# A change to a kernel

A Trainium2 kernel in raw Bass. Each change is traced through the code before it is run; then its result is given, and at the end why.

## The inputs

From the reference program:

~~~python
kernel_name = 'mk_decoder_preln_d4_seqx_r4_610c40'
~~~

The reference program's inputs, by name, type and shape:

~~~text
x: float32 [8, 256, 256]
ctx_1024: float32 [8, 256, 256]
mask_Bx1xSxS2_ik0: int32 [8, 1, 256, 256]
mask_Bx1xS2_ik0: int32 [8, 1, 256]
mask_BxS2_bk1: bool [8, 256]
L0_attn_in_proj_w: float32 [4864, 256]
L0_attn_in_proj_b: float32 [4864]
L0_attn_conv_w: float32 [2304, 4]
L0_attn_dt_bias: float32 [32]
L0_attn_A_log: float32 [32]
L0_attn_L: float32 [32, 15]
L0_attn_D: float32 [32]
L0_attn_norm_w: float32 [2048]
L0_attn_out_proj_w: float32 [256, 2048]
L0_attn_out_proj_b: float32 [256]
L0_xattn_Wq: float32 [256, 256]
L0_xattn_bq: float32 [256]
L0_xattn_Wk: float32 [256, 256]
L0_xattn_bk: float32 [256]
L0_xattn_Wv: float32 [256, 256]
L0_xattn_bv: float32 [256]
L0_xattn_Wo: float32 [256, 256]
L0_xattn_bo: float32 [256]
L0_ffn_gate_w: float32 [8, 256]
L0_ffn_gate_b: float32 [8]
L0_ffn_w1: float32 [8, 256, 256]
L0_ffn_b1: float32 [8, 256]
L0_ffn_w3: float32 [8, 256, 256]
L0_ffn_b3: float32 [8, 256]
L0_ffn_w2: float32 [8, 256, 256]
L0_ffn_b2: float32 [8, 256]
L0_ffn_ws1: float32 [512, 256]
L0_ffn_bs1: float32 [512]
L0_ffn_ws3: float32 [512, 256]
L0_ffn_bs3: float32 [512]
L0_ffn_ws2: float32 [256, 512]
L0_ffn_bs2: float32 [256]
L1_attn_Wq: float32 [256, 256]
L1_attn_Wk: float32 [256, 256]
L1_attn_Wv: float32 [256, 256]
L1_attn_Wo: float32 [256, 256]
L1_attn_bo: float32 [256]
L1_attn_w: float32 [16]
L1_attn_v: float32 [16]
L1_xattn_Wv: float32 [256, 256]
L1_xattn_Wk: float32 [256, 256]
L1_xattn_Wq: float32 [256, 256]
L1_xattn_Wo: float32 [256, 256]
L1_xattn_bo: float32 [256]
L1_ffn_w_gate: float32 [768, 256]
L1_ffn_w_up: float32 [768, 256]
L1_ffn_w_down: float32 [256, 768]
L2_attn_A: float32 [64]
L2_attn_B: float32 [64, 256]
L2_attn_C: float32 [256, 64]
L2_attn_D: float32 [256]
L2_attn_log_dt: float32 [256]
L2_ffn_switch_w: float32 [256, 8]
L2_ffn_switch_b: float32 [8]
L2_ffn_w1: float32 [8, 256, 1024]
L2_ffn_b1: float32 [8, 1024]
L2_ffn_w2: float32 [8, 1024, 256]
L2_ffn_b2: float32 [8, 256]
L3_attn_Wq: float32 [256, 256]
L3_attn_bq: float32 [256]
L3_attn_Wk: float32 [256, 256]
L3_attn_bk: float32 [256]
L3_attn_Wv: float32 [256, 256]
L3_attn_bv: float32 [256]
L3_attn_gamma: float32 [256]
L3_attn_beta: float32 [256]
L3_xattn_Wq: float32 [256, 512]
L3_xattn_Wkv: float32 [256, 1024]
L3_xattn_Wo: float32 [512, 256]
L3_xattn_ln_x_g: float32 [256]
L3_xattn_ln_x_b: float32 [256]
L3_xattn_ln_l_g: float32 [256]
L3_xattn_ln_l_b: float32 [256]
L3_xattn_ln_o_g: float32 [256]
L3_xattn_ln_o_b: float32 [256]
L3_ffn_gate_w: float32 [8, 256]
L3_ffn_we_gate: float32 [8, 256, 256]
L3_ffn_we_up: float32 [8, 256, 256]
L3_ffn_we_down: float32 [8, 256, 256]
L3_ffn_ws_gate: float32 [512, 256]
L3_ffn_ws_up: float32 [512, 256]
L3_ffn_ws_down: float32 [256, 512]
~~~

## The kernel

This version passes the check below. Parts that the changes do not touch are left out, as marked.

~~~python
from contextlib import ExitStack
import math
import numpy as np
import concourse.bass as bass
from concourse import mybir
P = 128
B, T, D = 8, 256, 256
N = B * T
NT = N // P
KD = D // P
TB = T // P
BLK = 512
NBLK = N // BLK
# ... lines 14 to 21 left out
ROWS = 8
# ... lines 23 to 26 left out
        self.nc, self.tag, self.ctx, self.by_name = nc, tag, ExitStack(), {}
# ... lines 28 to 37 left out
class Ring:
    def __init__(self, sig, name, bufs):
        self.filled, self.emptied, self.bufs = sig(name + "_filled"), sig(name + "_emptied"), bufs
        self.n_in = self.n_out = 0
    def claim(self, eng):
        if self.n_in >= len(self.bufs):
            eng.wait_ge(self.emptied, self.n_in - len(self.bufs) + 1)
        self.n_in += 1
        return self.bufs[(self.n_in - 1) % len(self.bufs)]
    def fill(self, ins):
        ins.then_inc(self.filled, 1)
    def take(self, eng):
        self.n_out += 1
        eng.wait_ge(self.filled, self.n_out)
        return self.bufs[(self.n_out - 1) % len(self.bufs)]
    def empty(self, ins):
        ins.then_inc(self.emptied, 1)
# ... lines 55 to 57 left out
    def link(self, ins):
        self.n += 1
        ins.then_inc(self.sem, 1)
        self.eng.wait_ge(self.sem, self.n)
class Core:
    def __init__(self, nc, ctx, dram):
        self.nc, self.dram = nc, dram
        sb = lambda name, shape, dt=F32: ctx.enter_context(nc.sbuf_tensor(name, shape, dt))
        self.x = sb("x_res", [P, NT, D])
        self.ctx = sb("ctx_tok", [P, NT, D])
        self.ctxT = sb("ctx_feat", [P, KD, N])
        self.xT = sb("x_feat", [P, KD, N])
        self.ident = sb("ident", [P, P])
        self.scattered = ctx.enter_context(nc.semaphore("rows_scattered"))
# ... lines 72 to 77 stand in the diff
    def tiles(self, stack, tag):
        return lambda name, shape, dt=F32: stack.enter_context(self.nc.sbuf_tensor(f"{tag}_{name}", shape, dt))
    def load(self, tag, pairs):
        nc, sig = self.nc, Signals(self.nc, tag)
        with nc.Block() as block:
            @block.sync
            def _(sp):
                for dst, src in pairs[0::2]:
                    sp.dma_start(dst, src).then_inc(sig("loaded_sp"), 16)
                sp.wait_ge(sig("loaded_sp"), 16 * len(pairs[0::2]))
            @block.scalar
            def _(act):
                for dst, src in pairs[1::2]:
                    act.dma_start(dst, src).then_inc(sig("loaded_act"), 16)
                if len(pairs) > 1:
                    act.wait_ge(sig("loaded_act"), 16 * len(pairs[1::2]))
        sig.clear()
        sig.close()
def transpose_tokens(c, tag, src, dstT):
    nc = c.nc
    sig = Signals(nc, tag)
# ... lines 99 to 116 left out
def normalise(c, tag, src, dst=None, dstT=None, gain=None, shift=None, eps=1e-5, loads=(), also=None):
    nc = c.nc
    sig = Signals(nc, tag)
    with ExitStack() as stack:
        sb = c.tiles(stack, tag)
# ... lines 122 to 126 left out
        with nc.Block() as block:
# ... lines 128 to 174 left out
            def _(act):
                if also is not None:
                    for n in range(NBLK):
                        for k in range(KD):
                            act.wait_ge(sig("also_turned"), KD * n + k + 1)
                            nc.scalar.activation(also[1][:, k, n * BLK:(n + 1) * BLK], c.banks[2 * n + k][:], ACT.Copy).then_inc(sig("also_taken"), 1)
                act.wait_ge(sig("var_eps"), 1)
                nc.scalar.activation(rstd[:, :, 1], rstd[:, :, 0], ACT.Sqrt).then_inc(sig("std"), 1)
                if dstT is not None:
                    for n in range(NBLK):
                        for k in range(KD):
                            act.wait_ge(sig("transposed"), KD * n + k + 1)
                            out, bank = dstT[:, k, n * BLK:(n + 1) * BLK], c.banks[2 * n + k]
                            if gain is None:
                                nc.scalar.activation(out, bank[:], ACT.Copy)
                            else:
# ... lines 191 to 197 stand in the diff
    UP, DOWN = KINDS * KD * F, F // P * D
    ROW = w[f"{tag}_w"].shape[2]
    act_fn = ACT.Silu if gated else ACT.Gelu_apprx_tanh
    NW, NX, W1 = 4, 10, D + 1
    with ExitStack() as stack:
        sb = c.tiles(stack, tag)
        xn = sb("xn", [P, top, NT, W1])
# ... lines 205 to 214 left out
        n_tiles, upto, before = sb("n_tiles", [P, R]), sb("upto", [P, R]), sb("before", [P, R])
# ... lines 216 to 224 left out
        xsT = [sb(f"xsT{i}", [P, KD, P]) for i in range(3)]
        gt = [sb(f"gt{i}", [P, M, P]) for i in range(2)] if gated else None
# ... lines 227 to 232 stand in the diff
            pairs += [(gate_b[:], w[f"{tag}_gate_b"].rearrange("(a n) -> a n", a=1).to_broadcast([P, R]))]
        if shared:
            s_up, s_down = sb("s_up", [P, KINDS, KD, shared]), sb("s_down", [P, SM, D])
            s_gt, s_lin = ([sb(f"{n}{i}", [P, BLK]) for i in range(2)] for n in ("s_gt", "s_lin"))
# ... lines 237 to 241 left out
        sig = Signals(nc, tag)
# ... lines 243 to 247 left out
        EARLY, MID, LATE = ([0, 1], [2], [3]) if shared else ([], [], [])
        FIRST = len(EARLY) * SM * KINDS
        MID_RISE = {2 + 2 * q: q for q in range(len(MID) * SM * KINDS)}
# ... lines 251 to 255 left out
        with nc.Block() as block:
            t_ring = Ring(sig, "t", c.banks[0:2])
            r_ring = Ring(sig, "r", c.banks[2:5])
# ... lines 259 to 269 left out
            def _(sp):
                for to, come_from in pairs:
                    sp.dma_start(to, come_from).then_inc(sig("loaded_sp"), 16)
                sp.wait_ge(sig("zeros"), 1)
                whole = xs_rows.rearrange("(p a) d -> p (a d)", p=P)
# ... lines 275 to 280 stand in the diff
                    if s >= NW:
                        sp.wait_ge(sig("fell"), s - NW + 1)
# ... lines 283 to 298 left out
            def _(pe):
                mm = nc.tensor.matmul
# ... lines 301 to 328 left out
                def rise(s):
                    pe.wait_ge(sig("xsT"), s + 1)
                    pe.wait_ge(sig(f"wt{s % NW}"), 16 * (s // NW + 1))
                    for q in range(KINDS * M):
                        kind, m = divmod(q, M)
# ... lines 334 to 338 left out
                        if q % 4 == 3:
                            r_ring.fill(last)
                def fall(s):
                    pe.wait_ge(sig("h"), M * (s + 1))
                    bank = y_ring.claim(pe)
# ... lines 344 to 349 stand in the diff
                        pe.wait_ge(sig("normed"), n + 1)
                        for k in range(KD):
                            bank = t_ring.claim(pe)
# ... lines 353 to 355 left out
                    if n:
                        pe.wait_ge(t_ring.emptied, KD * n)
                        for t in range(4 * n - 4, 4 * n):
                            for k in range(KD):
                                last = mm(logits[:, t, :], c.xT[:, k, t * P:(t + 1) * P], gate[:, k, :], start=(k == 0), stop=(k == KD - 1))
                last.then_inc(sig("logits"), 1)
# ... lines 362 to 367 stand in the diff
                for j in range(1, NT + 1):
                    last = mm(counts[:, j * R:], tri16[:, 1, :], flat[:, 0:(NT + 1 - j) * R], start=False, stop=(j == NT))
                last.then_inc(sig("counted"), 1)
                if shared:
                    rise_shared(0, range(1, SM))
                for q, n in enumerate(EARLY):
                    if q:
                        rise_shared(n)
# ... lines 376 to 381 stand in the diff
                        turn(s + 1)
                    rise(s)
                    if s in MID_RISE:
                        n, q = divmod(MID_RISE[s], SM * KINDS)
                        rise_unit(MID[n], *divmod(q, KINDS))
                    if s:
                        fall(s - 1)
                    if s in MID_FALL:
# ... lines 390 to 395 stand in the diff
            @block.scalar
            def _(act):
                a = nc.scalar.activation
                def rise_shared(q):
                    for m in range(SM):
# ... lines 401 to 408 left out
                        act.wait_ge(r_ring.emptied, r_ring.n_out)
# ... lines 410 to 413 left out
                def mid_unit(s):
                    q = MID_RISE[s]
                    m, kind = divmod(q, KINDS)
# ... lines 417 to 419 left out
                    act.wait_ge(r_ring.filled, at + 1)
                    act.wait_ge(r_ring.emptied, at)
                    to, fn = (s_gt, act_fn) if kind == 0 else (s_lin, ACT.Identity)
                    a(to[i % 2][:], r_ring.bufs[at % 3][:], fn, bias=s_b[:, kind, m % SM:m % SM + 1] if biases else 0.0).then_inc(r_ring.emptied, 1)
                    if kind == 1:
                        act.wait_ge(r_ring.emptied, at + 1)
# ... lines 426 to 428 left out
                for n in range(NBLK):
                    if 2 <= n + 1 < NBLK:
                        root(n + 1)
# ... lines 432 to 439 stand in the diff
                    bank = t_ring.take(act)
                    if s >= 3:
                        act.wait_ge(y_ring.filled, fall_in_y(s - 3) + 1)
                    t_ring.empty(a(xsT[s % 3][:], bank[:, 0:D].rearrange("p (k t) -> p k t", k=KD), ACT.Copy))
                    act.wait_ge(t_ring.emptied, t_ring.n_out)
# ... lines 445 to 447 left out
                for s in range(S):
                    if gated and s + 1 < S:
                        take_turned(s + 1)
                    if gated:
# ... lines 452 to 456 left out
                        if biases:
                            for m in range(M):
                                a(gt[s % 2][:, m, :], bank[:, m * P:(m + 1) * P], act_fn, bias=bias_of(s % NW, 0, m)).then_inc(sig("gt"), 1)
                        else:
                            a(gt[s % 2][:].rearrange("p m t -> p (m t)"), bank[:, 0:M * P], act_fn).then_inc(sig("gt"), M)
                        if s in MID_RISE:
                            mid_unit(s)
                    else:
                        for m in range(M):
                            if m % 4 == 0:
                                bank = r_ring.take(act)
                            if s >= 2 and m == 0:
                                act.wait_ge(y_ring.filled, s - 1)
                            a(h[s % 2][:, m, :], bank[:, m % 4 * P:(m % 4 + 1) * P], act_fn, bias=bias_of(s % NW, 0, m)).then_inc(sig("h"), 1)
# ... lines 471 to 477 stand in the diff
                    rise_shared(len(EARLY + MID) + q)
            @block.gpsimd
            def _(pool):
                nc.gpsimd.memset(zeros[:], 0.0).then_inc(sig("zeros"), 1)
                if top > 1:
                    for n in range(NBLK):
                        pool.wait_ge(sig("normed"), n + 1)
                        nc.gpsimd.tensor_copy(xn[:, 1, 4 * n:4 * n + 4, 0:D], xn[:, 0, 4 * n:4 * n + 4, 0:D]).then_inc(sig("copied"), 1)
                    pool.wait_ge(sig("copied"), NBLK)
# ... lines 487 to 510 left out
            def _(dve):
                ch = Chain(dve, sig("dve_chain"))
                v = nc.vector
                for n in range(NBLK + 1):
                    if n < NBLK:
                        ts = range(4 * n, 4 * n + 4)
# ... lines 517 to 532 left out
                v.tensor_copy(tri16[:], tri[:]).then_inc(sig("tri16"), 1)
                v.tensor_copy(xn[:, :, :, D:W1], row_ids[:].unsqueeze(3)).then_inc(sig("numbered"), 1)
# ... lines 535 to 540 stand in the diff
                else:
                    ch.link(v.tensor_copy(prob[:], logits))
                ch.link(v.tensor_reduce(best[:, 0, :], prob[:], AX.X, ALU.max))
                v.tensor_tensor(prob[:], prob[:], bc(best[:, 0, :]), ALU.subtract).then_inc(sig("centred"), 1)
# ... lines 545 to 593 left out
                def add_shared(n, js=range(4)):
# ... lines 595 to 597 left out
                    if biases and j == 3:
                        dve.wait_ge(y_ring.emptied, y_ring.n_out)
# ... lines 600 to 603 left out
                for q, n in enumerate(EARLY):
                    if q + 1 < len(EARLY):
# ... lines 606 to 615 stand in the diff
                if not gated:
                    take_turned(0)
                for s in range(S + 1):
                    if s < S:
                        if gated:
                            dve.wait_ge(sig("gt"), M * (s + 1))
                            if s >= 2:
                                dve.wait_ge(y_ring.filled, fall_in_y(s - 2) + 1)
# ... lines 624 to 635 left out
                    if s:
# ... lines 637 to 642 left out
                        if biases:
                            ins = v.tensor_tensor(ys[j % 4][:], bank, down_b(j % NW), ALU.add)
# ... lines 645 to 656 left out
                def combine(t):
                    dve.wait_ge(sig(f"loaded_back{t // 4}"), 16 * top)
# ... lines 659 to 667 left out
        sig.clear()
        sig.close()
# ... lines 670 to 676 stand in the diff
    nc, w = c.nc, c.dram
    NK, C = KT * P, H * DV
    causal = kind == "decay"
# ... lines 680 to 683 left out
    G = P // (rows * twins)
# ... lines 685 to 687 left out
    else:
        items = [(G * m + g, [(t, 0, NK)]) for m in range(H // G) for t in range(TB) for g in range(G)]
    n, S = len(items), len(items[0][1])
    W = sum(nk for _, _, nk in items[0][1])
# ... lines 692 to 701 stand in the diff
    turned = [(kind_, 0, i) for kind_, i in in_order if kind_ != "k"]
    for u in range(steps + LA):
        own = [("p", (u - LA) * G + d) for d in range(G)] if u >= LA else []
        turned += own[:G // 2] + [(kind_, r_, i) for r_, kind_, i in (units_at(u) if u < steps else []) if kind_ != "k"] + own[G // 2:]
    turn_index = {key: i for i, key in enumerate(turned)}
    n_emptied = {key: sum(by_dve(other) == by_dve(key) for other in turned[:i + 1]) for i, key in enumerate(turned)}
# ... lines 708 to 714 stand in the diff
        s_sb = [sb(f"s{i}", [P, W]) for i in range(NSB)]
        p_sb = [sb(f"p{i}", [P, W]) for i in range(NP)]
# ... lines 717 to 719 left out
        bias = [sb(f"bias{i}", [P, TB if kind == "pairs" else 1, NK]) for i in range(2)]
# ... lines 721 to 804 left out
        sig = Signals(nc, tag)
        with nc.Fori(0, B // ROWS) as turn:
            with nc.Block() as block:
# ... lines 808 to 810 left out
                t_emptied = lambda key: sig("t_emptied_dve" if by_dve(key) else "t_emptied_act")
                t_bank = lambda key: t_banks[turn_index[key] % 2]
# ... lines 813 to 819 stand in the diff
                    x_, c_ = xb[r % 2], cb[r % 2]
                    return (c_, i) if kind == "pairs" else (x_, i) if kind == "decay" else ((c_, i) if i < TB else (x_, i - TB))
# ... lines 822 to 825 left out
                def _(sp):
                    for r in range(ROWS if kind != "decay" else 0):
                        if r >= 2:
                            sp.wait_ge(sig("bias"), r - 1)
                        if kind == "pairs":
# ... lines 831 to 836 stand in the diff
                        i = turn_index[key]
                        if i >= 2:
                            pe.wait_ge(t_emptied(turned[i - 2]), n_emptied[turned[i - 2]])
                        return t_bank(key)
                    def project(r, what, i):
# ... lines 842 to 848 left out
                        if what == "k":
                            done = K_UNITS * r + i
                            if done:
                                pe.wait_ge(sig("k_taken"), done)
                            outs = r - 2 + (i >= K_EARLY)
# ... lines 854 to 860 stand in the diff
                                                            src[:, k, :], start=(k == 0), stop=(k == KD - 1))
# ... lines 862 to 868 stand in the diff
                            last.then_inc(t_filled, 1)
                    def output(r):
                        if r:
                            pe.wait_ge(sig("out_read"), r)
                        pe.wait_ge(sig("k_taken"), K_UNITS * min(ROWS, r + 2) + (K_EARLY if r + 2 < ROWS else 0))
# ... lines 874 to 893 left out
                    def transposes(j):
                        bank = claim(("p", j))
                        pe.wait_ge(sig("divided"), j + 1)
                        for b in range(W // P):
                            to = b if causal or twins == 1 else b % 2 * 2 + b // 2
                            last = nc.tensor.transpose(bank[:, to * P:(to + 1) * P], p_sb[j % NP][:, b * P:(b + 1) * P], c.ident[:])
                        last.then_inc(t_filled, 1)
                    def weigh(u):
# ... lines 902 to 906 left out
                        for kt in range(KT):
                            for d in range(G):
# ... lines 909 to 918 left out
                                last = nc.tensor.matmul(out, v[r % 2][:, kt, e * C + pair * DS:e * C + (pair + 1) * DS], come_from,
                                                        start=(e == 0 and kt == 0), stop=(e == twins - 1 and kt == KT - 1))
                        last.then_inc(sig("weighted"), 1)
                    pe.wait_ge(sig("sliced_x"), min(2, ROWS))
                    pe.wait_ge(sig("sliced_c"), min(2, ROWS))
                    for what, i in in_order:
                        project(0, what, i)
                    for u in range(-1, steps + LA + 1):
                        own = range((u - LA) * G, (u - LA + 1) * G) if LA <= u < steps + LA else []
                        for j in own[:G // 2]:
# ... lines 929 to 934 left out
                        if 0 <= u < steps:
# ... lines 936 to 942 stand in the diff
                            if step == 0:
# ... lines 944 to 949 stand in the diff
                    output(ROWS - 1)
                @block.scalar
                def _(act):
                    def slice_x(r):
                        nc.scalar.activation(xb[r % 2][:], c.xT[:, :, bass.ts(row_of(r), T)], ACT.Copy).then_inc(sig("sliced_x"), 1)
                    def take(key):
                        act.wait_ge(t_filled, turn_index[key] + 1)
                        return t_bank(key)
                    def project(r, what, i):
                        if what == "q":
                            bank = take(("q", r, i))
                            last = nc.scalar.activation(qT[r % 2][:, 2 * i:2 * i + 2, :], bank[:].rearrange("p (m t) -> p m t", m=2), ACT.Copy)
                        else:
# ... lines 963 to 969 stand in the diff
                        if r:
                            act.wait_ge(sig("projected"), r)
                        for t in range(n_cT):
                            part = cT[:] if n_cT == 1 else cT[:, :, t * P:(t + 1) * P]
                            nc.scalar.activation(part, acc[t][:].rearrange("p (k t) -> p k t", k=KC), ACT.Copy).then_inc(sig("cT"), 1)
                    def root(r):
                        if kind == "latent":
                            act.wait_ge(sig("var_eps"), r + 1)
                            nc.scalar.activation(rstd[:, :, 1], rstd[:, :, 0], ACT.Sqrt).then_inc(sig("std"), 1)
                    def exponent(g):
# ... lines 980 to 983 left out
                        for e, (t, at, nk) in enumerate(items[i][1]):
                            nc.scalar.activation(p_sb[g % NP][:, at:at + nk], s_sb[g % NSB][:, at:at + nk], ACT.Exp,
                                                 bias=nmax[r % 2][:, i, e:e + 1],
# ... lines 987 to 1019 left out
                def _(pool):
                    for r in range(ROWS):
                        for i, (h, segs) in enumerate(items):
                            g = r * n + i
                            pool.wait_ge(sig("reciprocal"), g + 1)
# ... lines 1025 to 1032 left out
                @block.vector
                def _(dve):
# ... lines 1035 to 1042 stand in the diff
                        dve.wait_ge(sig(f"mask{r % 2}"), 16 * (r // 2 + 1))
                        b_, m_ = bias[r % 2], mask[r % 2]
                        if kind == "pairs":
                            vec.tensor_scalar(b_[:], m_[:], 0.0, -1e20 * scale, ALU.is_equal, ALU.mult).then_inc(sig("bias"), 1)
                            dve.wait_ge(sig("bias"), r + 1)
                        if kind == "latent":
                            vec.memset(b_[:, :, T:NK], 0.0)
                            ch.link(vec.tensor_scalar(b_[:, :, 0:T], m_[:], 0.0, -1.0, ALU.not_equal, ALU.add))
                            vec.tensor_scalar(b_[:, :, 0:T], b_[:, :, 0:T], 3e38, None, ALU.mult).then_inc(sig("bias"), 1)
# ... lines 1052 to 1058 stand in the diff
                        else:
                            for e in range(2):
                                last = vec.tensor_scalar(kT[r % 2][:, e * MQ + m:e * MQ + m + 2, part * T:(part + 1) * T], feats,
                                                         twin[:, e:e + 1], None, ALU.mult)
                        last.then_inc(sig("k_taken"), 1)
                    def take_turned(j):
                        if j >= NPT:
                            dve.wait_ge(sig("weighted"), (j - NPT) // G + 1)
                        dve.wait_ge(t_filled, turn_index[("p", j)] + 1)
                        vec.tensor_copy(pT[j % NPT][:], t_bank(("p", j))[:, 0:W]).then_inc(sig("t_emptied_dve"), 1)
                    def scale_mask(g):
# ... lines 1070 to 1074 left out
                        if causal:
                            ins = vec.scalar_tensor_tensor(out=s[:], in0=bank[:, 0:W], scalar=1e-18, in1=rhat[:, items[i][0], :],
                                                           op0=ALU.max, op1=ALU.mult)
                        else:
                            ins = vec.scalar_tensor_tensor(out=s[:], in0=bank[:, 0:W], scalar=scale,
# ... lines 1080 to 1091 left out
                    def reciprocal(g):
                        r, i = divmod(g, n)
                        dve.wait_ge(sig("exp"), S * (g + 1))
                        rs = rsum[r % 2][:, i, :]
                        vec.reciprocal(rs, rs).then_inc(sig("reciprocal"), 1)
# ... lines 1097 to 1174 left out
def layer2_xattn(c):
    nc, w = c.nc, c.dram
    normalise(c, "n2x", c.x, dstT=c.xT)
    with ExitStack() as stack:
        sb = c.tiles(stack, "L2x")
        xb, cb, v = ([sb(f"{n}{i}", [P, TB, D]) for i in range(k)] for n, k in (("xb", 3), ("cb", 2), ("v", 3)))
        mask = [sb(f"mask{i}", [P, T], I32) for i in range(2)]
        bias = [sb(f"bias{i}", [P, T]) for i in range(2)]
# ... lines 1183 to 1185 left out
        sig = Signals(nc, "L2x")
        with nc.Fori(0, B // ROWS) as turn:
            with nc.Block() as block:
                s_ring = Ring(sig, "s", c.banks[0:3])
                t_ring = Ring(sig, "t", c.banks[3:5])
                o_ring = Ring(sig, "o", c.banks[5:8])
                row_of = lambda r: turn * ROWS + r
# ... lines 1193 to 1250 left out
                def _(dve):
# ... lines 1252 to 1261 left out
                    for i, (r, t) in enumerate(items):
# ... lines 1263 to 1265 left out
                            vec.tensor_copy(cb[r % 2][:], c.ctxT[:, :, bass.ts(row_of(r), T)]).then_inc(sig("sliced_c"), 1)
                            dve.wait_ge(sig(f"mask{r % 2}"), 16 * (r // 2 + 1))
                            vec.tensor_scalar(bias[r % 2][:], mask[r % 2][:], -1e9, None, ALU.mult).then_inc(sig("bias"), 1)
# ... lines 1269 to 1274 left out
                        dve.wait_ge(s_ring.emptied, i + 1)
# ... lines 1276 to 1283 left out
            sig.clear()
        sig.close()
# ... lines 1286 to 1300 stand in the diff
    MI = I // P
    UNITS = MI * NBLK
# ... lines 1303 to 1306 left out
    with ExitStack() as stack:
        sb = c.tiles(stack, "L1f")
# ... lines 1309 to 1320 left out
        def scale_of(ch, vec, t, factor=None):
# ... lines 1322 to 1333 left out
        def clip(ch, vec, a, low=True):
# ... lines 1335 to 1337 left out
        sig = Signals(nc, "L1f")
        with nc.Block() as block:
# ... lines 1340 to 1342 left out
            def pieces(n):
                outer, inner = (MI, KD) if n != "down" else (KD, MI)
# ... lines 1345 to 1537 left out
    L, S = 64, 64
# ... lines 1539 to 1543 left out
        sb = c.tiles(stack, "L2a")
# ... lines 1545 to 1604 left out
        sig = Signals(nc, "L2a")
# ... lines 1606 to 1674 left out
def layer3_attn(c):
    nc, w = c.nc, c.dram
    H, DH = 16, 16
    SHIFT = 0.21
    with ExitStack() as stack:
        sb = c.tiles(stack, "L3a")
        xn = sb("xn", [P, NT, D])
# ... lines 1682 to 1695 left out
        sig = Signals(nc, "L3a")
        with nc.Block() as block:
            qk_banks, v_bank, sum_bank, turned_bank, kv_bank, out_bank = c.banks[0:2], c.banks[2], c.banks[3], c.banks[4], c.banks[5], c.banks[6]
            @block.tensor
            def _(pe):
                mm = nc.tensor.matmul
# ... lines 1702 to 1851 left out
def layer0_xattn(c):
    nc, w = c.nc, c.dram
    H, DH, G = 16, 16, 4
    STEPS = H // G
    with ExitStack() as stack:
        sb = c.tiles(stack, "L0x")
# ... lines 1858 to 1862 left out
        xb, cb = ([sb(f"{n}{i}", [P, KD, T]) for i in range(2)] for n in ("xb", "cb"))
# ... lines 1864 to 1876 left out
        sig = Signals(nc, "L0x_z")
# ... lines 1878 to 1888 left out
        sig = Signals(nc, "L0x")
        with nc.Fori(0, B // ROWS) as turn:
            with nc.Block() as block:
# ... lines 1892 to 1894 left out
                row_of = lambda r: turn * ROWS + r
# ... lines 1896 to 1898 left out
                def _(pe):
                    mm = nc.tensor.matmul
# ... lines 1901 to 1978 left out
                def _(act):
# ... lines 1980 to 1985 left out
                    for r in range(ROWS):
# ... lines 1987 to 1989 left out
                        for m in range(KD):
                            part = bank[:, m * T:(m + 1) * T]
# ... lines 1992 to 2010 left out
                def _(pool):
                    tt = nc.gpsimd.tensor_tensor
                    def keys(r):
# ... lines 2014 to 2016 left out
                        for e in range(2):
                            own = lambda a: a.rearrange("p t (u e d) -> p t u e d", e=2, d=DH)[:, :, :, e, :]
# ... lines 2019 to 2023 left out
                def _(dve):
# ... lines 2025 to 2037 left out
                    def divide(r):
                        dve.wait_ge(sig("inverse"), KD * (r + 1))
                        dve.wait_ge(sig("weighted"), STEPS * (r + 1))
                        for t in range(TB):
                            ts = slice(t * P, (t + 1) * P)
# ... lines 2043 to 2088 left out
def layer0_attn(c):
    nc, w = c.nc, c.dram
    H, HD, DI, KC = 32, 64, 2048, 4
    MH = H * 16 // P
    MX = 18
    NPX, NPH = MX // 2, H // 2
    PAIRS = B * NPH
# ... lines 2096 to 2102 left out
    FIRST, LAST = -NPH, PAIRS + 6
# ... lines 2104 to 2124 left out
    with ExitStack() as stack:
        sb = c.tiles(stack, "L0a")
        wd = sb("wd", [P, 2, KD, MH * P])
        wout = sb("wout", [P, DI // P, D])
        norm = sb("norm", [P, DI // P])
# ... lines 2130 to 2149 left out
        pre, sp = sb("pre", [P, 2, MH, T]), sb("sp", [P, 2, MH, T])
# ... lines 2151 to 2165 left out
        sig = Signals(nc, "L0a_c")
# ... lines 2167 to 2183 left out
        sig = Signals(nc, "L0a")
        with nc.Block() as block:
# ... lines 2186 to 2215 left out
            def _(pe):
                mm, tp = nc.tensor.matmul, nc.tensor.transpose
                def claim(key):
                    i = index[key]
                    if i >= 3:
                        taken(pe, order[i - 3])
                    return bank_of(key)
# ... lines 2223 to 2245 left out
                def inner(rho, _):
# ... lines 2247 to 2311 left out
                def values(g):
# ... lines 2313 to 2322 left out
                    for t in range(TB):
                        ts = slice(t * P, (t + 1) * P)
                        for j in range(2):
                            mm(y_bank[j * HD:(j + 1) * HD, ts], of(j, t), e[:, j, ts], start=True, stop=False)
                        for j in range(2):
                            own = g % 2 * P + j * HD
# ... lines 2329 to 2343 left out
            def _(act):
                a = nc.scalar.activation
                def empty(ins, key):
                    ins.then_inc(emptied_by(key), 1)
# ... lines 2348 to 2369 left out
                def decays(rho, n):
# ... lines 2371 to 2377 left out
                    for j in range(2):
                        last = a(pre[:, i, m + j, :], bank[:, j * T:(j + 1) * T], ACT.Identity, bias=bd[:, i, m + j:m + j + 1],
                                 scale=lcol[:, m + j:m + j + 1] if i == 0 else 1.0)
# ... lines 2381 to 2491 left out
            def _(dve):
# ... lines 2493 to 2495 left out
                def empty(ins, key):
                    ins.then_inc(emptied_by(key), 1)
# ... lines 2498 to 2514 left out
                    empty(vec.tensor_tensor(far[g // 2 % 2][:], bank, rise[g // GRP % 2][:, g % GRP:g % GRP + 2, :], ALU.mult), ("F", g, 0))
# ... lines 2516 to 2526 left out
                def masked_rows(g):
# ... lines 2528 to 2530 left out
                    ins = vec.tensor_tensor(ru[g % 2][:], bank[:].rearrange("p (j t) -> p j t", j=2),
# ... lines 2532 to 2685 left out
    def experts(tag, gate, ups, down, biases=None, down_b=None):
# ... lines 2687 to 2788 left out
        sig = Signals(nc, "last")
# ... lines 2790 to 2800 left out
    dram = {k: nc.dram_tensor(f"in_{k}", v.shape, mybir.dt.from_np(v.dtype), kind="ExternalInput").ap()
            for k, v in arrays.items()}
# ... lines 2803 to 2807 left out
~~~

## The check

Each version is built for the chip and then run in the instruction-level simulator with its race detector on. The run must end, and the outputs must be finite and agree with the reference within bounds. A version can fail by a data race, a semaphore race, a deadlock, NaN or inf, wrong values, a read of memory that it has not written, or a refusal by the build. The simulator fills memory that was never written with NaN and refuses most reads of bytes that still belong to an earlier tile. The race detector takes semaphore waits and drains, with what follows from them, as order. Queue order serves between TensorE's matmuls and transposes, except in the row-tile case below; on another engine it does not order a compute instruction's write after an earlier compute instruction's read, whatever the distance. It also counts as data races, when nothing orders them, two engines on one PSUM bank and 32-partition quadrant, reads included; two matmuls from different row tiles of one tiling mode into one bank and quadrant; and two Pool instructions in which different Q7 cores both read or both write the same 16 partitions, the cores being counted from each operand's start partition. A wait on an engine's compute instruction covers its earlier compute instructions. Most reads of SBUF or PSUM bytes last written under another tensor's name are refused, padding included.

## Change 1, to the kernel above

~~~diff
--- before.py
+++ after.py
@@ -72,6 +72,8 @@
         self.returned = [ctx.enter_context(nc.semaphore(f"rows_returned{i}")) for i in range(4)]
         self.n_scattered, self.n_returned = 0, [0] * 4
         self.context_to_turn = False
+        self.kv_rows = nc.dram_tensor("context_keys_values", [B, P, 2 * KD * BLK], F32).ap()
+        self.kv_written = [ctx.enter_context(nc.semaphore(f"keys_values_written{i}")) for i in range(4)]
         self.xs_rows = nc.dram_tensor("rows_by_expert", [(2 * NT + 7) * P, D + 1], F32).ap()
         self.ys_rows = nc.dram_tensor("rows_by_token", [SPARE + 2 * N, D], F32).ap()
         self.banks = [ctx.enter_context(nc.psum_tensor(f"bank{i}", [P, BLK], F32)) for i in range(8)]
@@ -191,7 +193,7 @@
                                 nc.scalar.activation(out, bank[:], ACT.Identity, bias=shift[:, k:k + 1], scale=gain[:, k:k + 1])
         sig.clear()
     sig.close()
-def routed(c, tag, top, F, gated, biases, renorm=False, capacity=None, shared=0):
+def routed(c, tag, top, F, gated, biases, renorm=False, capacity=None, shared=0, context=None):
     nc, w = c.nc, c.dram
     R, M, KINDS, SM = 8, F // P, 1 + gated, shared // P
     S = top * NT + R - 1
@@ -227,6 +229,12 @@
         h = [sb(f"h{i}", [P, M, P]) for i in range(2)]
         ys = [sb(f"ys{i}", [P, D]) for i in range(4)]
         zeros = sb("zeros", [P, 8 * W1])
+        if context:
+            ctx_w, ctx_ln = sb("ctx_w", [P, 2, KD, BLK]), sb("ctx_ln", [P, 4, KD])
+            c_stats, c_mv, c_rstd = sb("c_stats", [P, NT, 6]), sb("c_mv", [P, NT, 2]), sb("c_rstd", [P, NT, 3])
+            staged = [zeros[:, i * BLK:(i + 1) * BLK] for i in range(4)]
+        IN_FRONT, CTX_ITEMS = (14, 8 * NBLK) if context else (0, 0)
+        T_FIRST = KD * NBLK * (2 if context else 1)
         pairs = [(gate[:], w[f"{tag}_gate"]), (iota[:], w["iota64"][:, 0:S]), (tri[:], w["tri_strict_ones"]),
                  (row_ids[:], w["row_ids"][:, 0:top, :]), (spare_ids[:], w["spare_ids"][:, 0:S])]
         if biases:
@@ -275,6 +283,10 @@
                 for q in range(0, S, 8):
                     n = min(8, S - q)
                     sp.dma_start(whole[:, q * W1:(q + n) * W1], zeros[:, 0:n * W1]).then_inc(sig("cleared"), 16)
+                if context:
+                    sp.dma_start(ctx_ln[:], w[f"{context}_ln"]).then_inc(sig("ctx_w"), 16)
+                    sp.dma_start(ctx_w[:, 0], w[f"{context}_wk"]).then_inc(sig("ctx_w"), 16)
+                    sp.dma_start(ctx_w[:, 1], w[f"{context}_wv"]).then_inc(sig("ctx_w"), 16)
                 sp.wait_ge(sig("owner"), 1)
                 for s in range(S):
                     e = sp.value_load(owner_i[0:1, s:s + 1], min_val=0, max_val=R - 1)
@@ -344,6 +356,27 @@
                     for m in range(M):
                         last = mm(bank, h[s % 2][:, m, :], falling(s % NW, m), start=(m == 0), stop=(m == M - 1))
                     y_ring.fill(last)
+                def turn_context(n):
+                    pe.wait_ge(sig("c_normed"), n + 1)
+                    for k in range(KD):
+                        bank = t_ring.claim(pe)
+                        for j in range(4):
+                            last = nc.tensor.transpose(bank[:, j * P:(j + 1) * P], c.ctx[:, 4 * n + j, k * P:(k + 1) * P], c.ident[:])
+                        t_ring.fill(last)
+                def project_context(i):
+                    n, q = divmod(i, 8)
+                    if i == 0:
+                        pe.wait_ge(sig("ctx_w"), 16 * 3)
+                        pe.wait_ge(t_ring.emptied, T_FIRST)
+                    bank = r_ring.claim(pe)
+                    for k in range(KD):
+                        if q < 4:
+                            last = mm(bank[:], ctx_w[:, 0, k, q * P:(q + 1) * P], c.ctxT[:, k, n * BLK:(n + 1) * BLK],
+                                      start=(k == 0), stop=(k == KD - 1))
+                        else:
+                            t = 4 * n + q - 4
+                            last = mm(bank[:], c.ctxT[:, k, t * P:(t + 1) * P], ctx_w[:, 1, k, :], start=(k == 0), stop=(k == KD - 1))
+                    r_ring.fill(last)
                 pe.wait_ge(sig("loaded_sp"), 16 * len(pairs))
                 for n in range(NBLK + 1):
                     if n < NBLK:
@@ -362,6 +395,8 @@
                 pe.wait_ge(sig("tri16"), 1)
                 if shared:
                     rise_shared(0, [0])
+                if context:
+                    turn_context(0)
                 pe.wait_ge(sig("taken"), 1)
                 flat = taken[:].rearrange("p t e -> p (t e)")
                 mm(counts, tri16[:, 0, :], flat, start=True, stop=False)
@@ -376,6 +411,11 @@
                         fall_shared(q - 1)
                 if shared:
                     fall_shared(len(EARLY) - 1)
+                if context:
+                    for n in range(1, NBLK):
+                        turn_context(n)
+                for i in range(IN_FRONT):
+                    project_context(i)
                 turn(0)
                 for s in range(S):
                     if s + 1 < S:
@@ -390,6 +430,8 @@
                         n, j = divmod(MID_FALL[s], 4)
                         fall_tile(len(EARLY) + n, j)
                 fall(S - 1)
+                for i in range(IN_FRONT, CTX_ITEMS):
+                    project_context(i)
                 for q, n in enumerate(LATE):
                     rise_shared(n)
                     fall_shared(len(EARLY + MID) + q)
@@ -432,8 +474,38 @@
                     for k in range(KD):
                         bank = t_ring.take(act)
                         t_ring.empty(a(c.xT[:, k, n * BLK:(n + 1) * BLK], bank[:], ACT.Copy))
+                def take_context(n):
+                    for k in range(KD):
+                        bank = t_ring.take(act)
+                        t_ring.empty(a(c.ctxT[:, k, n * BLK:(n + 1) * BLK], bank[:], ACT.Identity,
+                                       bias=ctx_ln[:, 3, k:k + 1], scale=ctx_ln[:, 2, k:k + 1]))
+                def store_context(i):
+                    n, q = divmod(i, 8)
+                    if i >= 4:
+                        act.wait_ge(c.kv_written[i % 4], 16 * (i // 4))
+                    bank = r_ring.take(act)
+                    r_ring.empty(a(staged[i % 4], bank[:], ACT.Copy))
+                    act.wait_ge(r_ring.emptied, r_ring.n_out)
+                    if q < 4:
+                        to = c.kv_rows[2 * n:2 * n + 2, :, q * T:(q + 1) * T].rearrange("r p t -> p r t")
+                        act.dma_start(to, staged[i % 4].rearrange("p (r t) -> p r t", r=2)).then_inc(c.kv_written[i % 4], 16)
+                    else:
+                        r, j = divmod(4 * n + q - 4, TB)
+                        to = c.kv_rows[r, :, 4 * T + j * BLK:4 * T + (j + 1) * BLK]
+                        act.dma_start(to, staged[i % 4]).then_inc(c.kv_written[i % 4], 16)
+                if context:
+                    act.wait_ge(sig("c_var"), 1)
+                    a(c_rstd[:, :, 1], c_rstd[:, :, 0], ACT.Sqrt).then_inc(sig("c_std"), 1)
+                    act.wait_ge(sig("ctx_w"), 16 * 3)
+                    take_context(0)
                 act.wait_ge(sig("centred"), 1)
                 a(prob[:], prob[:], ACT.Exp).then_inc(sig("exp"), 1)
+                if context:
+                    for n in range(1, NBLK):
+                        take_context(n)
+                    act.wait_ge(sig("cleared"), 16 * ((S + 7) // 8))
+                    for i in range(IN_FRONT):
+                        store_context(i)
                 for q in range(len(EARLY)):
                     rise_shared(q)
                 def take_turned(s):
@@ -471,7 +543,9 @@
                             if m % 4 == 3:
                                 act.wait_ge(sig("h"), s * M + m + 1)
                                 act.sem_inc(r_ring.emptied, 1)
-                r_ring.n_out = FIRST + len(MID_RISE) + S * KINDS * M // 4
+                r_ring.n_out = FIRST + len(MID_RISE) + S * KINDS * M // 4 + IN_FRONT
+                for i in range(IN_FRONT, CTX_ITEMS):
+                    store_context(i)
                 if LATE:
                     act.wait_ge(r_ring.emptied, r_ring.n_out)
                 for q in range(len(LATE)):
@@ -535,6 +609,20 @@
                 v.tensor_scalar(less64[:], iota[:, 0:R], -64.0, None, ALU.add)
                 v.memset(ones[:], 1.0)
                 ch.link(v.memset(taken[:, NT, :], 0.0))
+                if context:
+                    for t in range(NT):
+                        last = v.bn_stats(c_stats[:, t, :], c.ctx[:, t, :])
+                    ch.link(last)
+                    for t in range(NT):
+                        last = v.bn_aggr(c_mv[:, t, :], c_stats[:, t, :])
+                    ch.link(last)
+                    v.tensor_scalar_add(c_rstd[:, :, 0], c_mv[:, :, 1], 1e-5).then_inc(sig("c_var"), 1)
+                    dve.wait_ge(sig("c_std"), 1)
+                    ch.link(v.reciprocal(c_rstd[:, :, 2], c_rstd[:, :, 1]))
+                    for n in range(NBLK):
+                        for t in range(4 * n, 4 * n + 4):
+                            last = v.tensor_scalar(c.ctx[:, t, :], c.ctx[:, t, :], c_mv[:, t, 0:1], c_rstd[:, t, 2:3], ALU.subtract, ALU.mult)
+                        last.then_inc(sig("c_normed"), 1)
                 dve.wait_ge(sig("logits"), 1)
                 if biases:
                     ch.link(v.tensor_tensor(prob[:], logits, each(gate_b), ALU.add))
@@ -606,10 +694,10 @@
                         product(q + 1)
                     add_shared(n)
                 def take_turned(s):
-                    bank = t_ring.bufs[(KD * NBLK + s) % 2]
-                    dve.wait_ge(t_ring.filled, KD * NBLK + s + 1)
+                    bank = t_ring.bufs[(T_FIRST + s) % 2]
+                    dve.wait_ge(t_ring.filled, T_FIRST + s + 1)
                     if s >= 3:
-                        dve.wait_ge(r_ring.filled, 2 * (s - 2))
+                        dve.wait_ge(r_ring.filled, 2 * (s - 2) + IN_FRONT)
                     v.tensor_copy(xsT[s % 3][:], bank[:, 0:D].rearrange("p (k t) -> p k t", k=KD)).then_inc(sig("xsT"), 1)
                     dve.wait_ge(sig("xsT"), s + 1)
                     v.sem_inc(t_ring.emptied, 1)
@@ -670,7 +758,7 @@
 def layer0_ffn(c):
     routed(c, "L0f", 2, 256, gated=True, biases=True, shared=512)
 def layer2_ffn(c):
-    routed(c, "L2f", 1, 1024, gated=False, biases=True)
+    routed(c, "L2f", 1, 1024, gated=False, biases=True, context="L3x")
 def layer3_ffn(c):
     routed(c, "L3f", 2, 256, gated=True, biases=False, renorm=True, capacity=640, shared=512)
 def softmax_attention(c, tag, H, rows, MQ, KT, DV, kind, scale, norm=None):
@@ -692,10 +780,11 @@
     PER_ROW = n // G
     LA, NP, NPT, NSB, RLAG = (2, 12, 8, 8, 4) if twins == 2 else (2, 6, 4, 4, 3)
     total, steps = ROWS * n, ROWS * n // G
+    OWN = 1 if kind == "latent" else 0
     if MQ == 2:
         UNITS = [[("k", 0)], [("q", 0)], [("v", 0)], [("v", 1)]]
     else:
-        UNITS = [[("k", 0)], [("k", 1)], [("q", 0)], [("q", 1)], [("v", 0)], [("k", 2), ("v", 1)], [("k", 3), ("v", 2)], [("v", 3)]]
+        UNITS = [[("q", 0)], [("q", 1)], [("k", 0)], [], [("k", 1)], [("v", 0)], [("v", 1)], []]
     in_order = [unit for kind_ in "qkv" for step_units in UNITS for unit in step_units if unit[0] == kind_]
     units_at = lambda u: [(r_, *unit) for r_ in [u // PER_ROW + 1] if r_ < ROWS for unit in UNITS[u % PER_ROW]]
     by_dve = lambda key: twins == 2 and key[0] == "p" and key[1] % G == G - 1
@@ -708,7 +797,7 @@
     with ExitStack() as stack:
         sb = c.tiles(stack, tag)
         xb = [sb(f"xb{i}", [P, KD, T]) for i in range(2)]
-        cb = [sb(f"cb{i}", [P, KD, T]) for i in range(2)]
+        cb = [sb(f"cb{i}", [P, KD, T]) for i in range(2)] if kind != "latent" else xb
         qT = [sb(f"qT{i}", [P, MQ, T]) for i in range(2)]
         kT = [sb(f"kT{i}", [P, twins * MQ, NK]) for i in range(2)]
         v = [sb(f"v{i}", [P, KT, twins * C]) for i in range(2)]
@@ -813,7 +902,7 @@
                 acc = c.banks[NS + 2:7]
                 out_bank = c.banks[7]
                 n_cT = len(acc)
-                K_UNITS = MQ * (NK // T) // 2
+                K_UNITS = MQ * (NK // T - OWN) // 2
                 K_EARLY = sum(what == "k" for step_units in UNITS[:LA + 1] for what, _ in step_units)
                 row_of = lambda r: turn * ROWS + r
                 def source(i, r):
@@ -831,6 +920,13 @@
                             sp.dma_start(mask[r % 2][:], w["mask_pairs"][row_of(r)]).then_inc(sig(f"mask{r % 2}"), 16)
                         if kind == "latent":
                             sp.dma_start(mask[r % 2][:, 0, :], w["mask_bool"][row_of(r)].to_broadcast([P, T])).then_inc(sig(f"mask{r % 2}"), 16)
+                            if r == 0:
+                                for i in range(4):
+                                    sp.wait_ge(c.kv_written[i], 16 * 2 * NBLK)
+                            if r >= 2:
+                                sp.wait_ge(sig("weighted"), (r - 1) * PER_ROW)
+                            sp.dma_start(kT[r % 2][:, :, 0:T], c.kv_rows[r, :, 0:MQ * T].rearrange("p (m t) -> p m t", m=MQ)).then_inc(sig(f"kv{r % 2}"), 16)
+                            sp.dma_start(v[r % 2][:, 0:TB, :], c.kv_rows[r, :, MQ * T:].rearrange("p (j d) -> p j d", j=TB)).then_inc(sig(f"kv{r % 2}"), 16)
                 @block.tensor
                 def _(pe):
                     def claim(key):
@@ -854,7 +950,7 @@
                             if outs > 0:
                                 pe.wait_ge(sig("out_read"), outs)
                             for j in (2 * i, 2 * i + 1):
-                                m, part = j % MQ, j // MQ
+                                m, part = j % MQ, j // MQ + OWN
                                 src = source(part * TB, r)[0]
                                 for k in range(KD):
                                     last = nc.tensor.matmul(out_bank[:, (j - 2 * i) * T:(j - 2 * i + 1) * T], wk[:, k, m * P:(m + 1) * P],
@@ -862,7 +958,7 @@
                             last.then_inc(sig("k_ready"), 1)
                         if what == "v":
                             bank = claim(("v", r, i))
-                            src, j = source(i, r)
+                            src, j = source(i + OWN * TB, r)
                             for k in range(KD):
                                 last = nc.tensor.matmul(bank[:, 0:C], src[:, k, j * P:(j + 1) * P], wv[:, k, :],
                                                         start=(k == 0), stop=(k == KD - 1))
@@ -936,7 +1032,8 @@
                             for r, what, i in units_at(u):
                                 if u % PER_ROW == 0:
                                     pe.wait_ge(sig("sliced_x"), r + 1)
-                                    pe.wait_ge(sig("sliced_c"), r + 1)
+                                    if kind != "latent":
+                                        pe.wait_ge(sig("sliced_c"), r + 1)
                                 project(r, what, i)
                         if u + 1 < steps:
                             r, step = divmod(u + 1, PER_ROW)
@@ -944,6 +1041,8 @@
                                 key = ("q", r, MQ // 2 - 1)
                                 pe.wait_ge(t_emptied(key), n_emptied[key])
                                 pe.wait_ge(sig("k_taken"), K_UNITS * (r + 1))
+                                if kind == "latent":
+                                    pe.wait_ge(sig(f"kv{r % 2}"), 32 * (r // 2 + 1))
                             scores(u + 1)
                         for j in own[G // 2:]:
                             transposes(j)
@@ -963,7 +1062,7 @@
                             bank = take(("v", r, i))
                             for e in range(twins):
                                 own = lambda a: a.rearrange("p (u e d) -> p u e d", e=twins, d=DV)[:, :, e, :]
-                                last = nc.scalar.activation(own(v[r % 2][:, i, e * C:(e + 1) * C]), own(bank[:, 0:C]), ACT.Copy)
+                                last = nc.scalar.activation(own(v[r % 2][:, i + OWN * TB, e * C:(e + 1) * C]), own(bank[:, 0:C]), ACT.Copy)
                         last.then_inc(sig("t_emptied_act"), 1)
                     def output(r):
                         act.wait_ge(sig("weighted"), (r + 1) * PER_ROW)
@@ -1035,8 +1134,9 @@
                     ch = Chain(dve, sig("dve_chain"))
                     vec = nc.vector
                     def slice_c(r):
-                        src = c.ctxn if kind == "latent" else c.ctxT
-                        vec.tensor_copy(cb[r % 2][:], src[:, :, bass.ts(row_of(r), T)]).then_inc(sig("sliced_c"), 1)
+                        if kind == "latent":
+                            return
+                        vec.tensor_copy(cb[r % 2][:], c.ctxT[:, :, bass.ts(row_of(r), T)]).then_inc(sig("sliced_c"), 1)
                     def hide(r):
                         if kind == "decay":
                             return
@@ -1052,7 +1152,7 @@
                             dve.wait_ge(sig("bias"), r + 1)
                     def project(r, i):
                         dve.wait_ge(sig("k_ready"), K_UNITS * r + i + 1)
-                        m, part = 2 * i % MQ, 2 * i // MQ
+                        m, part = 2 * i % MQ, 2 * i // MQ + OWN
                         feats = out_bank[:].rearrange("p (m t) -> p m t", m=2)
                         if twins == 1:
                             last = vec.tensor_copy(kT[r % 2][:, m:m + 2, part * T:(part + 1) * T], feats)
@@ -1286,15 +1386,10 @@
 def layer3_xattn(c):
     with ExitStack() as stack:
         sb = c.tiles(stack, "L3xn")
-        c.ctxn = sb("ctxn", [P, KD, N])
-        affine = sb("affine", [P, 4, KD])
-        c.load("L3xn_ld", [(affine[:], c.dram["L3x_ln"])])
-        with ExitStack() as inner:
-            xn = c.tiles(inner, "L3xm")("xn", [P, NT, D])
-            normalise(c, "n3x", c.x, dst=xn)
-            normalise(c, "n3y", xn, dstT=c.xT, gain=affine[:, 0, :], shift=affine[:, 1, :])
+        xn, affine = sb("xn", [P, NT, D]), sb("affine", [P, 4, KD])
+        normalise(c, "n3x", c.x, dst=xn, loads=[(affine[:], c.dram["L3x_ln"])])
         softmax_attention(c, "L3x", 8, 64, 4, 4, 64, "latent", 1.0 / 64.0,
-                          norm=dict(src=c.ctx, dstT=c.ctxn, gain=affine[:, 2, :], shift=affine[:, 3, :]))
+                          norm=dict(src=xn, dstT=c.xT, gain=affine[:, 0, :], shift=affine[:, 1, :]))
 def layer1_ffn(c):
     nc, w = c.nc, c.dram
     I = 768
~~~

### Trace

1. Hunks in order.
- Core: adds DRAM `kv_rows` [8, 128, 2048] and four semaphores `kv_written`.
- `routed`: adds `context`. New tiles are `ctx_w`, `ctx_ln`, `c_stats`, `c_mv` and `c_rstd`; `staged` holds four views of `zeros`. `IN_FRONT, CTX_ITEMS` = 14, 32 and `T_FIRST` = 16.
- SP: three loads on `ctx_w`.
- PE: `turn_context` on `t_ring`, `project_context` on `r_ring`.
- ACT: `take_context`, `store_context`, `r_ring.n_out` + 14.
- DVE: context statistics, in-place normalise of `c.ctx`, shifted ring counts in `take_turned`.
- `layer2_ffn` passes `context="L3x"`.
- `softmax_attention`: `OWN`, a new `UNITS`, `cb` aliased to `xb` for latent, `K_UNITS`, `part`, `source(i + OWN * TB)`, SP loads of `kT` and `v` on `kv0`/`kv1`, one `sliced_c` wait made conditional, a `kv` wait, and `slice_c` returning early for latent.
- `layer3_xattn`: `ctxn` and the second normalise are removed.

2. Staging: `zeros` has 8·257 = 2056 columns and the views end at 2048. S = 16+7 = 23, so three clearing DMAs run. Does ACT overwrite zeros that are still being read? `act.wait_ge(sig("cleared"), 16 * ((S + 7) // 8))` waits for 48, the full count of all three, before item 0. The clearing DMAs are therefore finished with those bytes.

3. The t ring. Eight fills come from x, then eight from the context, with ACT emptying all 16. PE runs `turn_context(0)` after signalling `logits` and before waiting for `taken`. DVE raises `c_var` before it waits for `logits`, and ACT answers with `c_std`. ACT takes context block 0, then waits for `centred`, which needs DVE and the `logits` PE has already signalled. No cycle appears. `project_context(0)` waits for `t_ring.emptied` 16, so DVE's later increments from `T_FIRST + s` cannot mix with ACT's.

4. The r ring. M = 8 gives two banks per s. PE claims 14, then 46, then 18. ACT takes 14, then 46, and sets `n_out` to 0+0+46+14 = 60, agreeing with PE. DVE's xsT guard at s = 3 is 2·1+14 = 16, which is rise(0) complete. These counts agree.

5. DVE chain: `bn_stats`, link, `bn_aggr`, link, `c_var`; reciprocal linked; then the normalise reads linked values. The in-place `tensor_scalar` covers the same elements on input and output. `c_normed` reaches n+1 before PE transposes block n. All of these operands lie in SBUF, within the rules for VectorE.

6. `kv_written`: 32 items over four slots give 8·16 = 128 each, and SP waits for `16 * 2 * NBLK` = 128. Each slot has one DMA in flight, because `store_context` waits `16 * (i // 4)` first. Layout: item q < 4 writes columns qT..(q+1)T for two rows; q ≥ 4 writes 1024 + j·512. The read-back splits at MQ·T = 1024, which matches.

7. Are the last four staged stores waited for before `zeros` is released? ACT issues items 28..31 and no printed wait in `routed` covers them; `kv_written` 128 is next awaited inside the L3x attention. The Trainium skill's DMA page says only the full semaphore count shows that data has landed. Whether the end of the block covers the DMAs, and which tiles of a following layer fall on those bytes, is not shown. This stays a possible race.

8. L3x, K side. K_UNITS = 4·(2−1)//2 = 2, and `UNITS` has k0 and k1. K_EARLY over the first three steps is 1 (k0 at step 2). `part` = 0 + 1, so the feature write goes to columns T..2T while DMA fills 0..T. These are disjoint. `v` units 0 and 1 become tiles 2 and 3, whose source is `(x_, i - TB)`. That is consistent with v0 and v1 arriving by DMA.

9. `kv0`/`kv1`: row r issues two DMAs, 32 per row, and PE waits `32 * (r // 2 + 1)` at step 0. For r = 2, SP waits for `weighted` 8, so row 0's scores and weighings are complete before `kT[0]` and `v[0]` are overwritten; PE had already passed its wait for 32. For r = 7 the guard is 48. Both hold. Whether the unprinted head of `weigh` names a v unit that no longer exists cannot be decided here.

10. The removed producer. `slice_c` was the printed incrementer of `sliced_c`: `vec.tensor_copy(cb[r % 2][:], ...).then_inc(sig("sliced_c"), 1)`. For latent it now does `return` first, so that increment is never issued. Which waits remain? The one inside the step loop is now under `if kind != "latent":`. PE's prologue, however, has
`pe.wait_ge(sig("sliced_x"), min(2, ROWS))`
`pe.wait_ge(sig("sliced_c"), min(2, ROWS))`
before `for what, i in in_order: project(0, what, i)`. No hunk touches those lines: the hunks at 862 and 936 both have an offset of 96, so nothing between them changed in length, and the hunks themselves do not cover these lines.

11. Does another increment meet it? `slice_x` on ACT raises `sliced_x` only. The `sliced_c` in `layer2_xattn` belongs to `Signals(nc, "L2x")`, not to this layer's `sig`. SP's added loads raise `kv`. With ROWS = 8 the wait needs 2 while the value stays 0 for L3x. PE stops before row 0's projections, so `k_ready`, the q and v banks, scores and `weighted` never come. SP stops at r = 2 waiting for `weighted` 8, and DVE stops in `project` waiting for `k_ready`.

12. Remaining place: `layer3_xattn` now normalises x once to `xn`, then passes `src=xn` with gain and shift rows 0 and 1. That reproduces the two former normalisations. The context uses rows 2 and 3 with eps 1e-5, the same scale and shift.

13. Ranking: the stuck wait on `sliced_c` holds on every schedule once L3x starts. The unawaited staged stores of step 7 come earlier in the program, but depend on unshown allocation and block exit. The forecast is a hang in the latent attention, with PE waiting for `sliced_c` to reach 2.

Verdict before the run: it deadlocks (chance of passing: 4 in 100).

### Result

The version failed with a data race.

~~~text
RaceCondition: Single-core race (core 0)
WRITE(L3x_n_stats) without proper synchronization with prior op READ(L2f_zeros) that updates keys_values_written1 to 128, but this WRITE only waited on keys_values_written1 >= 112. The prior op is SDMA packets on HWDGE queue of Activation (qActDynamicHW) engines 0,1,2,3,4,5,6,7,8,9,10,11,12,13,14,15 (#30 on engine 0).
Prior Instruction I-30678 : ACT DMACopy wait:S[L2f_r_emptied]>=76 out=[dt.float32@context_keys_values_set+1574400:[[2048, 128], [1, 512]]] in=[dt.float32@L2f_zeros_set+512:[[2056, 128], [1, 512]]] queue=qActDynamicHW mode=Copy oob_is_err=True cce_op=AluOpType.bypass single_packet=False ant_dge_precooked=True  update:S[keys_values_written1]+=16
Current Instruction I-32528 : DVE BNStats out=[dt.float32@L3x_n_stats_set:[[96, 128], [1, 6]]] in=[dt.float32@L3xn_xn_set:[[4096, 128], [1, 256]]] 
~~~

## Trying a fix

Step 7 found it: I-30678 is item 29 (slot 1, source offset 512), whose full count is 128; 112 is only ACT's wait before issuing it. L3x_n_stats reuses those zeros. ACT must await all four slots before routed ends. Step 10's sliced_c wait needs the same latent guard.

~~~diff
--- before.py
+++ after.py
@@ -547,4 +547,7 @@
                 for i in range(IN_FRONT, CTX_ITEMS):
                     store_context(i)
+                if context:
+                    for i in range(4):
+                        act.wait_ge(c.kv_written[i], 16 * (CTX_ITEMS // 4))
                 if LATE:
                     act.wait_ge(r_ring.emptied, r_ring.n_out)
@@ -1017,5 +1020,6 @@
                         last.then_inc(sig("weighted"), 1)
                     pe.wait_ge(sig("sliced_x"), min(2, ROWS))
-                    pe.wait_ge(sig("sliced_c"), min(2, ROWS))
+                    if kind != "latent":
+                        pe.wait_ge(sig("sliced_c"), min(2, ROWS))
                     for what, i in in_order:
                         project(0, what, i)
~~~

Each slot carries eight stores, so 16 * (32 // 4) = 128 covers items 28 to 31 before ACT leaves the block and zeros is released. The stores need nothing later, so this wait cannot block. The second guard removes a wait that no latent increment meets. The remaining risk is L3x itself, which has not yet run: the left-out guards on xb reuse were written for the old unit order. Chance of passing: 66 in 100.

The patched version deadlocked.

~~~text
DeadlockException: Deadlock detected!
simulate(): machine quiescent with 43 timeline(s) still parked — deadlock:
  core 0 I-32718: parked on SemWait { wait: SyncWait { sync_type: semaphore, id: 183, ant_name: Some("L3x_weighted"), wait_mode: sem_ge_imm, wait_value: Some(16), wait_reg: None }, receive_overhead_ns: 0 }
  core 0 I-33103: parked on DeviceAcquire { device: Engine { engine: PE, component: WAIT_STAGE }, role: OTHER, parts: DeviceParts { mask: 65535, mode: 0 } }
  core 0 I-33103: parked on SemWait { wait: SyncWait { sync_type: semaphore, id: 227, ant_name: Some("L3x_out_read"), wait_mode: sem_ge_imm, wait_value: Some(1), wait_reg: None }, receive_overhead_ns: 29 }
  core 0 I-33104: parked on DeviceAcquire { device: Engine { engine: PE, component: WAIT_STAGE }, role: OTHER, parts: DeviceParts { mask: 65535, mode: 0 } }
[cut]
~~~

### A second try, on top of the first

The first fault is gone; a second one that it hid now shows. PE's I-33103 waits for `out_read` 1, and SP, at r = 3, waits for `weighted` 16, so row 1 is unfinished. In `project`, `outs = r - 2 + (i >= K_EARLY)` gives 1 for row 2's k1. The new `UNITS` puts k0 at step 2 and k1 at step 4, so `UNITS[:LA + 1]` counts one k and `K_EARLY` is 1. PE thus asks for row 0's output read at step 4; the old late k units stood at steps 5 and 6. Likely, since the loop is left out and the message cut, that output or its read comes only later in an engine's order. A repair must make both k units early: k0 and k1 at steps 0 and 1, as formerly.

~~~diff
--- before.py
+++ after.py
@@ -788,5 +788,5 @@
         UNITS = [[("k", 0)], [("q", 0)], [("v", 0)], [("v", 1)]]
     else:
-        UNITS = [[("q", 0)], [("q", 1)], [("k", 0)], [], [("k", 1)], [("v", 0)], [("v", 1)], []]
+        UNITS = [[("k", 0)], [("k", 1)], [("q", 0)], [("q", 1)], [("v", 0)], [("v", 1)], [], []]
     in_order = [unit for kind_ in "qkv" for step_units in UNITS for unit in step_units if unit[0] == kind_]
     units_at = lambda u: [(r_, *unit) for r_ in [u // PER_ROW + 1] if r_ < ROWS for unit in UNITS[u % PER_ROW]]
~~~

`K_EARLY` becomes 2, so row 2's k1 has outs = 0 and needs no output read. `output(0)` then asks for `k_taken` 6, which steps 0 and 1 of row 1 supply. Every remaining unit keeps the step it had in the passing kernel, and the empty steps resemble the last row, which projects nothing ahead. What remains at risk is the left-out guard on `xb`, and values, which no run has yet compared. Chance of passing: 77 in 100.

The patched version passed the check.

The run confirms that the three hunks together pass; it does not test the `sliced_c` guard alone, and the patched version was not run on a chip. The patch cures the missing order and the block, but gives up the change's q-first order and the gap between its two k units, and moves v0 and v1 one step earlier. That the output or its read comes later was guessed from left-out lines. "A repair must make both k units early" is too strong: k1 at step 5, where the old k2 stood, is another candidate. "ACT must await all four slots before routed ends" is too strong as well: a wait at any point that is ordered before the next write into those bytes would serve. The units keep their former steps by index only: k0, k1, v0 and v1 now make the x half, which the passing kernel made as k2 and k3 at steps 5 and 6 and as v2 and v3 at steps 6 and 7.

## Why change 1 failed

A compute engine may write over the bytes of a DMA's source only once semaphore waits and drains, with what follows from them, show the DMA complete; here a wait for the DMA's full count would serve. The message reports that this order is missing, and the Trainium skill's DMA page agrees: only the full count shows that the data has landed. Before the change `zeros` was the source of the clearing DMAs only, and no store from it was issued late in the block.

A chip is exposed too, because a late store would send statistics to `kv_rows`. Not run; the stores may often finish in time.

The second fault has another rule: an in-order engine must not wait for a result that stands behind that wait in its own order, or behind an instruction of another engine that needs what the wait holds up. Which of the two it was here, the cut message and the left-out lines do not show. Formerly the two early k units of a row needed reads of outputs up to row r - 3 only, and the later two stood further on in the row.

The trace in hindsight. Step 7 reached the place and named items 28..31, but closed it as "a possible race" because the exit of the block was unsettled. Step 13 then ranked the hang first, although it noted that the stores come earlier in the program.

The printed code points to the answer on the block, and the race message settles it. `load` ends its own block with `sp.wait_ge(sig("loaded_sp"), 16 * len(pairs[0::2]))`, which would be needless if leaving a block finished its DMAs. The change itself waits for `kv_written` in the latent attention, so the stores were expected to outlive `routed`. `zeros` does not: it belongs to that function's `ExitStack`, and `layer3_xattn` allocates new tiles afterwards. A missing wait is reported from the order alone, without depending on timing.

The hang of steps 10 and 11 stands on the printed code, but no run showed it, because the first try mended it together with the race. The deadlock that did show is a different one. Step 8 computed the `K_EARLY` of 1 and went on to the columns, without putting it into `outs` for row 2's k1. The patched version gives the two k units the steps that the old k0 and k1 had.

To carry over. When a change stages DMA stores in a tile of a function's stack, check that the full count of the last store in every slot is awaited before those bytes are written again, most simply before the stack releases the tile. A wait in the later consumer guards the destination, but not the source bytes that are reused before it. When a change moves units between steps, recompute each count derived from their places, and follow it into every wait that uses it.
